# Gated cross-attention block followed by routed and shared expert feed-forward

A Trainium2 kernel in raw Bass, and a series of changes to it. Each change is traced through the code, then its result is given.

The first scope walks 64 batches of 128 rows: layer norm, queries and keys, attention, a tanh-gated residual, a second norm and top-4 routing. SP moves data, Pool builds the stacked query and key operands and the low parts of the split weights, Scalar copies PSUM out and takes the exponentials, and Vector does statistics, maxima and the residual. Batches 0 to 4 and the last ones are unrolled, and the middle ones run in a loop of two batches per turn. The second scope walks 16 tiles of 512 rows through the shared expert while 16 pairs of routed experts are worked in: Pool gathers a pair's rows into `xe`, and its weighted result is added to `out_rows` through `eo`. Inside a scope nothing but semaphores orders the engines; most of their counts name a batch, a tile or a pair.

## The inputs

The reference program's inputs, by name, type and shape:

~~~text
x: float32 [64, 128, 512]
ctx_512: float32 [64, 128, 128]
g_xattn: float32 [1]
g_ffn: float32 [1]
L0_ffn_Wr: float32 [512, 32]
L0_ffn_Wg: float32 [32, 512, 352]
L0_ffn_Wu: float32 [32, 512, 352]
L0_ffn_Wd: float32 [32, 352, 512]
L0_ffn_Wsg: float32 [512, 1408]
L0_ffn_Wsu: float32 [512, 1408]
L0_ffn_Wsd: float32 [1408, 512]
L0_ffn_Wse: float32 [512, 1]
~~~

## The kernel

This version passes the check below. Parts that the changes do not touch are left out, as marked.

~~~python
import concourse.bass as bass
from concourse import mybir
from contextlib import ExitStack
F32 = mybir.dt.float32
F32R = mybir.dt.float32r
U32 = mybir.dt.uint32
I32 = mybir.dt.int32
ALU = mybir.AluOpType
ACT = mybir.ActivationFunctionType
AX = mybir.AxisListType
NB, S, E = 64, 128, 512
NH, NKV, D = 32, 8, 16
G = NH // NKV
KC = E // 128
TOK = NB * S
NE, TOPK, CAP = 32, 4, 64
FE, FS = 352, 1408
FC = FS // 128
EPS = 1e-5
NC = 4
ROW = E + 2 * TOPK
TILE = 512
NT = TOK // TILE
TB = TILE // S
NPAIR = NE // 2
FEC = [(0, 128), (128, 128), (256, FE - 256)]
WCH = FS // (NB // 2)
def wait(eng, sem, value):
    if not isinstance(value, int) or value > 0:
        eng.wait_ge(sem, value)
def alone(eng, sem):
    eng.sem_inc(sem, 1)
# ... lines 33 to 35 left out
    def inc(self, ins, n=1):
        self.at += n
        ins.then_inc(self.sem, n)
    def value(self):
        return self.base + self.at + self.turn
    def wait(self, eng):
        eng.wait_ge(self.sem, self.value())
# ... lines 43 to 61 left out
def build(nc, x, ctx_in, g_xattn, g_ffn, Wr, Wg, Wu, Wd, Wsg, Wsu, Wsd, Wse, out):
    x_t = x
    out_rows = out.rearrange("b s e -> (b s) e")
    xn_dram = nc.dram_tensor("xn_rows", (TOK + 1, ROW), F32, kind="Internal").ap()
    xT_dram = nc.dram_tensor("xn_cols", (KC, 128, TOK), F32, kind="Internal").ap()
    stack = ExitStack()
    with stack:
        def maker(scope):
            def sb(name, shape, dt=F32):
                return scope.enter_context(nc.sbuf_tensor(name, shape, dt))
            def ps(name, shape, dt=F32):
                return scope.enter_context(nc.psum_tensor(name, shape, dt))
            def sem(name):
                return scope.enter_context(nc.semaphore(name))
# ... lines 76 to 86 left out
        WORK = TOK // 4
# ... lines 88 to 92 left out
        with ExitStack() as scope:
# ... lines 94 to 161 left out
            FIRST, LAST = 5, 61
            def iterations(eng, body, count=None):
                for b in range(FIRST):
                    body(Batch((b - 1) // 2, b - 2 * ((b - 1) // 2)))
                start = count.at if count else 0
                with eng.Fori((FIRST - 1) // 2, (LAST - 1) // 2) as pair:
                    if count:
                        count.turn = (pair - (FIRST - 1) // 2) * count.per_turn
                    body(Batch(pair, 1))
                    body(Batch(pair, 2))
                if count:
                    assert count.at - start == count.per_turn, count.at - start
                    count.turn = 0
                    count.at = start + count.per_turn * ((LAST - FIRST) // 2)
                for b in range(LAST, NB + 4):
                    body(Batch((b - 1) // 2, b - 2 * ((b - 1) // 2)))
            def weights_load(B):
                return B.off == 1 and (not isinstance(B.pair, int) or 0 <= B.pair < NB // 2)
            def weights_split(B):
                return B.off == 2 and (not isinstance(B.pair, int) or 0 <= B.pair < NB // 2)
            def w_cols(tensor, pair):
                return tensor[:, :, :, :].rearrange("p w k n -> p (w k) n")[:, :, bass.ts(pair, WCH)]
            block = scope.enter_context(nc.Block())
            @block.sync
            def _(sp):
# ... lines 187 to 196 left out
                def body(B):
                    if isinstance(B.n, int) and B.n == 0:
                        load_in(B)
                        load_in(B + 1)
                        load_in(B + 2)
                    for c in range(NC):
                        m = (B - 1, 3) if c == 0 else (B, c - 1)
                        if m[0].ok:
                            b, cc = m
                            wait(sp, mt_done, 4 * b.n + cc + 1)
                            for g2 in range(2):
                                sp.dma_start(qt[b.par][64 * g2:64 * g2 + 1, cc, :].bitcast(F32),
                                             mt[cc % 2][4 * g2:4 * g2 + 4, :].bitcast(F32)).then_inc(mrow_in[cc % 2], 16)
                        if c == 0:
                            if (B - 1).ok:
                                wait(sp, x2_done, (B - 1).n - 1)
                                sp.dma_start(xres[(B - 1).par][:, :], x_t[(B - 1).n]).then_inc(xres_in[(B - 1).par], 16)
                            if (B - 3).ok:
                                b = B - 3
                                wait(sp, xn_done, b.n + 1)
                                sp.dma_start(xn_dram[bass.ts(b.n, 128), 0:E], xn[b.par][:, :]).then_inc(xn_out[b.par], 16)
                        if c == 1:
                            if (B + 3).ok:
                                load_in(B + 3)
                            if B.ok:
                                wait(sp, pv_mm, 2 * (B.n - 1))
                                if isinstance(B.n, int) and B.n < 2:
                                    sp.wait_ge(pads, 4)
                                sp.dma_start(vals[B.par][:, :, 0:D], ctx_in[B.n].rearrange("t (g d) -> t g d", d=D)).then_inc(v_in[B.par], 16)
                            if (B - 3).ok:
                                b = B - 3
                                wait(sp, xnT_done, b.n + 1)
                                alone(sp, spare_s)
                                sp.dma_start(xT_dram[:, :, bass.ts(b.n, 128)].rearrange("k p t -> p k t"), xnT[b.par][:, :, :]).then_inc(xnT_out[b.par], 16)
                        if c == 2 and (B - 2).ok:
                            b = B - 2
                            wait(sp, x2_done, b.n + 1)
                            sp.dma_start(out_rows[bass.ts(b.n, 128), :], x2[b.par][:, :]).then_inc(x2_out[b.par], 16)
                    if weights_load(B):
                        wait(sp, wlo_done, B.pair)
                        alone(sp, spare_s)
                        for w, src in enumerate((Wsg, Wsu)):
                            sp.dma_start(wst[:, w, :, :], src.rearrange("(k p) n -> p k n", p=128)[:, :, bass.ts(B.pair, WCH)]).then_inc(wst_in, 16)
                    if isinstance(B.n, int) and B.n == LAST:
                        for i in range(2):
                            sp.wait_ge(xnT_out[i], 32)
                        sp.dma_start(x_first[:, :, :], xT_dram[:, :, 0:TILE].rearrange("k p t -> p k t")).then_inc(x_first_in, 16)
# ... lines 244 to 249 left out
            def _(pool):
                nc.gpsimd.memset(ident[:, :], 0.0).then_inc(id0, 1)
                pool.wait_ge(id0, 1)
                nc.gpsimd.affine_select(out=ident[:, :], in_=ident[:, :], compare_op=ALU.not_equal, fill=1.0, base=0,
                                        pattern=[[-1, 128]], channel_multiplier=1).then_inc(consts, 1)
                nc.gpsimd.memset(mhalf[:, :], -0.5).then_inc(id0, 1)
                pool.wait_ge(id0, 2)
                nc.gpsimd.iota(iota_e[:, :], pattern=[[1, NE]], base=0, channel_multiplier=0,
                               allow_small_or_imprecise_dtypes=True).then_inc(id0, 1)
                pool.wait_ge(id0, 3)
                nc.gpsimd.iota(key_of[:, :], pattern=[[-S, NB]], base=TOK, channel_multiplier=-1,
                               allow_small_or_imprecise_dtypes=True).then_inc(id0, 1)
                pool.wait_ge(id0, 4)
                pool.wait_ge(pads, 8)
                chain = Count(pool_chain)
                def inverse_root(b, stat, mv, ve, rs, used, done):
                    pool.wait_ge(stat, b.n + 1)
                    alone(pool, spare_p)
                    chain.inc(nc.gpsimd.tensor_scalar(ve[:, :], mv[b.par][:, 1:2], EPS, None, ALU.add))
                    chain.wait(pool)
                    wait(pool, used, b.n)
                    alone(pool, spare_p)
                    nc.gpsimd.tensor_tensor(rs[:, :], ve[:, :], mhalf[:, :], ALU.pow).then_inc(done, 1)
                def k_stacks(b):
                    pool.wait_ge(kv_in[b.par], 16 * (b.half + 1))
                    wait(pool, k_mm, b.n)
                    alone(pool, spare_p)
                    kin = kv[b.par][:, :].rearrange("p (g d) -> p g d", d=D)
                    nc.gpsimd.tensor_scalar(ks[:, :, 16:32].bitcast(F32R), kin, 1.0, 0.0, ALU.mult, ALU.add)
                    chain.inc(nc.gpsimd.tensor_scalar(ks[:, :, 48:64].bitcast(F32R), kin, 1.0, 0.0, ALU.mult, ALU.add))
                    chain.wait(pool)
                    nc.gpsimd.tensor_tensor(ks[:, :, 32:48], kin, ks[:, :, 16:32], ALU.subtract).then_inc(ks_done, 1)
                def q_stacks(b):
                    pool.wait_ge(qraw_done, b.n + 1)
                    wait(pool, tq_mm, 4 * (b.n - 1))
                    alone(pool, spare_p)
                    def stack(part, g2):
                        return qs[b.par][:, :, :, g2, 16 * part:16 * part + 16]
                    def heads(g2):
                        return qraw[b.par][:, :].rearrange("p (c g i d) -> p c g i d", g=2, i=G, d=D)[:, :, g2, :, :]
                    for part in (1, 2):
                        for g2 in range(2):
                            last = nc.gpsimd.tensor_scalar(stack(part, g2).bitcast(F32R), heads(g2), 1.0, 0.0, ALU.mult, ALU.add)
                    chain.inc(last)
                    chain.wait(pool)
                    for g2 in range(2):
                        last = nc.gpsimd.tensor_tensor(stack(3, g2), heads(g2), stack(1, g2), ALU.subtract)
                    last.then_inc(qs_done, 1)
                def body(B):
                    if isinstance(B.n, int) and B.n == 0:
                        inverse_root(B, stat1, mv1, ve1, rs1, qraw_done, rs1_done)
                        k_stacks(B)
                        q_stacks(B)
                        inverse_root(B + 1, stat1, mv1, ve1, rs1, qraw_done, rs1_done)
                    if (B + 1).ok:
                        k_stacks(B + 1)
                        q_stacks(B + 1)
                    if (B + 2).ok:
                        inverse_root(B + 2, stat1, mv1, ve1, rs1, qraw_done, rs1_done)
                    if (B - 2).ok:
                        inverse_root(B - 2, stat2, mv2, ve2, rs2, xn_done, rs2_done)
                    b = B - 4
                    if b.ok:
                        pool.wait_ge(top_done, b.n + 1)
                        alone(pool, spare_p)
                        nc.gpsimd.tensor_copy(top_val[:, bass.ts(b.n, TOPK)], v8[:, 0:TOPK])
                        nc.gpsimd.tensor_copy(gate_z[:, bass.ts(b.n, 1)], lg[:, NE:NE + 1])
                        nc.gpsimd.tensor_copy(top_idx[:, bass.ts(b.n, TOPK)], idx_f[:, :])
                        nc.gpsimd.tensor_tensor(two_sum[:, :, :], is_top[:, 0:2, :], is_top[:, 2:4, :], ALU.add).then_inc(kept, 1)
                        pool.wait_ge(kept, b.n + 1)
                        alone(pool, spare_p)
                        chain.inc(nc.gpsimd.tensor_tensor(one_sum[:, :], two_sum[:, 0, :], two_sum[:, 1, :], ALU.add))
                        chain.wait(pool)
                        alone(pool, spare_p)
                        nc.gpsimd.tensor_tensor(chosen[:, bass.ts(b.n, 1), :].rearrange("p a e -> p (a e)"), one_sum[:, :],
                                                key_of[:, bass.ts(b.n, 1)].to_broadcast([128, NE]), ALU.mult)
                    if weights_split(B):
                        pool.wait_ge(whi_done, B.pair + 1)
                        alone(pool, spare_p)
                        nc.gpsimd.tensor_tensor(w_cols(wgu_l, B.pair), wst_cols, w_cols(wgu_h, B.pair).bitcast(F32), ALU.subtract).then_inc(wlo_done, 1)
                chain.per_turn = 2 * (1 + 1 + 1 + 1 + 1)
                iterations(pool, body, chain)
            @block.scalar
            def _(act):
                act.wait_ge(g_in, 32)
                nc.scalar.activation(tanh_x[:, :], gx[:, :], ACT.Tanh).then_inc(tanh_done, 1)
                nc.scalar.activation(tanh_f[:, :], gf[:, :], ACT.Tanh).then_inc(tanh_done, 1)
                act.wait_ge(pads, 8)
                def k_evac(b):
                    act.wait_ge(k_mm, b.n + 1)
                    wait(act, p2_mm, 4 * (b.n - 1))
                    nc.scalar.activation(kt[b.par][0:64, :, 0:128], p_pv[0:64, :].rearrange("p (c t) -> p c t", c=NC), ACT.Copy)
                    nc.scalar.activation(kt[b.par][64:128, :, 128:256], p_pv[64:128, :].rearrange("p (c t) -> p c t", c=NC),
                                         ACT.Copy).then_inc(kt_done, 1)
                def q_evac(b, c):
                    act.wait_ge(tq_mm, 4 * b.n + c + 1)
                    wait(act, p2_mm, 4 * (b.n - 2) + c + 1)
                    nc.scalar.activation(qt[b.par][:, c, :], p_tq[:, :], ACT.Copy).then_inc(tq_done, 1)
                def pv_evac(b, s):
                    act.wait_ge(pv_mm, 2 * b.n + s + 1)
                    wait(act, ot_mm, 2 * (b.n - 1) + s + 1)
                    nc.scalar.activation(ot_sb[s][:, :], p_pv[:, :], ACT.Copy).then_inc(pv_done, 1)
                def body(B):
                    if isinstance(B.n, int) and B.n == 0:
                        k_evac(B)
                        q_evac(B, 0)
                    for c in range(NC):
                        b = B - 1
                        if b.ok:
                            act.wait_ge(p2_mm, 4 * b.n + c + 1)
                            wait(act, pv_mm, 2 * (b.n - 1) + c // 2 + 1)
                            nc.scalar.activation(probs[c][:, :], p_exp[:, :, :].rearrange("p a b -> p (a b)"), ACT.Exp,
                                                 scale=float(D) ** -0.5).then_inc(exp_done, 1)
                        if c == 1 and (B - 3).ok:
                            b = B - 3
                            act.wait_ge(xnT_mm, b.n + 1)
                            wait(act, xnT_out[b.par], 16 * b.half)
                            wait(act, lg_mm, b.n - 1)
                            nc.scalar.activation(xnT[b.par][:, :, :].rearrange("p k t -> p (k t)"), p_pv[:, :], ACT.Copy).then_inc(xnT_done, 1)
                        if c == 0 and (B - 2).ok:
                            pv_evac(B - 2, 1)
                        if c == 2 and (B - 1).ok:
                            pv_evac(B - 1, 0)
                        if c == 3 and (B + 1).ok:
                            k_evac(B + 1)
                        if c < 3 and B.ok:
                            q_evac(B, c + 1)
                        if c == 3 and (B + 1).ok:
                            q_evac(B + 1, 0)
                        b, cc = (B - 1, 3) if c == 0 else (B, c - 1)
                        if b.ok:
                            act.wait_ge(mt_mm, 4 * b.n + cc + 1)
                            wait(act, mrow_in[cc % 2], 32 * (2 * b.n + cc // 2))
                            nc.scalar.activation(mt[cc % 2][:, :], p_mt[:, :], ACT.Copy).then_inc(mt_done, 1)
                    if weights_split(B):
                        act.wait_ge(wst_in, 32 * (B.pair + 1))
                        nc.scalar.activation(w_cols(wgu_h, B.pair), wst_cols, ACT.Copy).then_inc(whi_done, 1)
                iterations(act, body)
            @block.vector
            def _(dve):
# ... lines 390 to 405 left out
                def stats(source, st):
                    chain.inc(nc.vector.bn_stats(st[:, :], source))
                    return chain.value()
                def aggregate(b, st, count, mv, done):
                    dve.wait_ge(dve_chain, count)
                    alone(dve, spare_d)
                    nc.vector.bn_aggr(mv[b.par][:, :], st[:, :]).then_inc(done, 1)
                def stats_x(b):
                    dve.wait_ge(x_in[b.par], 16 * (b.half + 1))
                    return stats(xs[b.par][:, :], st1)
                def layer_norm(b, source, mv, rs, ready, target, done):
                    dve.wait_ge(ready, b.n + 1)
                    nc.vector.tensor_scalar(target[b.par][:, :], source[b.par][:, :], mv[b.par][:, 0:1], rs[:, 0:1],
                                            ALU.subtract, ALU.mult).then_inc(done, 1)
                def norm_x(b):
                    wait(dve, qs_done, b.n - 1)
                    layer_norm(b, xs, mv1, rs1, rs1_done, qraw, qraw_done)
                def p_out():
                    return p_ot[:, :].rearrange("p (i q r) -> p i q r", i=G, q=4)
                def invert_sums(b, s):
                    dve.wait_ge(ot_mm, 2 * b.n + s + 1)
                    chain.inc(nc.vector.reciprocal(rec[:, :].rearrange("p (i q) -> p i q", i=G), p_out()[:, :, :, D]))
                    return chain.value()
                def normalise(b, s, count):
# ... lines 430 to 432 left out
                    ov = o_sb[:, 256 * s:256 * s + 256].rearrange("p (q i d) -> p i q d", q=4, i=G)
                    rv = rec[:, :].rearrange("p (i q) -> p i q", i=G).unsqueeze(3).to_broadcast([128, G, 4, D])
                    nc.vector.tensor_tensor(ov, p_out()[:, :, :, 0:D], rv, ALU.mult).then_inc(ot_done, 1)
                def body(B):
                    if isinstance(B.n, int) and B.n == 0:
                        aggregate(B, st1, stats_x(B), mv1, stat1)
                        norm_x(B)
                        aggregate(B + 1, st1, stats_x(B + 1), mv1, stat1)
                    for c in range(NC):
                        if c == 2 and (B - 2).ok:
                            b = B - 2
                            dve.wait_ge(ot_done, 2 * b.n + 2)
                            dve.wait_ge(xres_in[b.par], 16 * (b.half + 1))
                            wait(dve, x2_out[b.par], 16 * b.half)
                            nc.vector.scalar_tensor_tensor(x2[b.par][:, :], o_sb[:, :], tanh_x[:, 0:1], xres[b.par][:, :],
                                                           ALU.mult, ALU.add).then_inc(x2_done, 1)
                        if c == 2 and (B - 4).ok:
                            b = B - 4
# ... lines 451 to 463 left out
                        if B.ok:
                            dve.wait_ge(p1_mm, 4 * B.n + c + 1)
                            wait(dve, mt_mm, 4 * B.n + c - 1)
                            nc.vector.tensor_reduce(negmax[c % 2][:, :].rearrange("p (g i) -> p i g", i=G),
                                                    p_max[:, :, :].rearrange("p a (h g t) -> p (a h) g t", g=2, t=128),
                                                    AX.X, ALU.max, negate=True).then_inc(max_done, 1)
                        if c == 0:
                            if (B + 1).ok:
                                norm_x(B + 1)
                            if (B + 2).ok:
                                x_stats = stats_x(B + 2)
                        if c == 2 and (B - 4).ok:
                            dve.wait_ge(lg_done, (B - 4).n + 1)
                            alone(dve, spare_d)
                            chain.inc(nc.vector.max(v8[:, :], lg[:, 0:NE]))
                            top_count = chain.value()
                        if c == 2 and (B - 2).ok:
# ... lines 481 to 603 left out
        with ExitStack() as scope:
# ... lines 605 to 608 left out
            xh = sb("xh", [128, KC, TILE], F32R)
            xl = sb("xl", [128, KC, TILE], F32R)
            act_f = sb("act_f", [128, TILE])
            hh = [sb(f"hh{i}", [128, TILE], F32R) for i in range(2)]
            hl = [sb(f"hl{i}", [128, TILE], F32R) for i in range(2)]
            xe = sb("xe", [128, ROW])
            eh = sb("eh", [128, FE])
            ehT = sb("ehT", [128, 3, 128])
            eo = sb("eo", [CAP, E])
            cur_idx = sb("cur_idx", [128, 1], U32)
            cur_tok = [sb(f"cur_tok{h}", [CAP, 1], U32) for h in range(2)]
            cur_w = sb("cur_w", [128, 1])
            cur_e = sb("cur_e", [128, 1])
            cur_g = sb("cur_g", [128, TB])
            e_of = sb("e_of", [128, NPAIR])
            weq = sb("weq", [128, TOPK])
            egu = ew[:, :].rearrange("p (h w k f) -> p h w k f", h=2, w=2, k=KC)
            edn = ew[:, 0:2 * 3 * E].rearrange("p (h c n) -> p h c n", h=2, c=3)
            xraw = chosen[:, :, :].rearrange("p b e -> p (b e)").rearrange("p (k t) -> p k t", k=KC)
            xeT = top[:, :, :].rearrange("p a n -> p (a n)").rearrange("p (k t) -> p k t", k=KC)
            y1 = xe[0:CAP, 0:E]
            zeros = xe[0:1, :]
            keys = ew[:, 0:WORK]
            at = [WORK]
            def part(n):
                at[0] += n
                assert at[0] <= 2 * 2 * KC * FE
# ... lines 636 to 651 left out
            ND = len(down_pieces)
# ... lines 653 to 663 left out
            rows_in, rows_out, add_done = sem("rows_in"), sem("rows_out"), sem("add_done")
            edn_in = sem("edn_in")
            xe_in, xeT_mm, xeT_done, eg_mm, eu_mm = sem("xe_in"), sem("xeT_mm"), sem("xeT_done"), sem("eg_mm"), sem("eu_mm")
            esilu_done, eh_done, ehT_mm, ehT_done, ed_mm = sem("esilu_done"), sem("eh_done"), sem("ehT_mm"), sem("ehT_done"), sem("ed_mm")
            eo_in, eo_out, eo_done, y_done = sem("eo_in"), sem("eo_out"), sem("eo_done"), sem("y_done")
            spare_p2, spare_s2 = sem("spare_p2"), sem("spare_s2")
            cur_set, wcur_set, eo_zero = sem("cur_set"), sem("wcur_set"), sem("eo_zero")
            eof_set, weq_done, cur_w_set, cur_e_set = sem("eof_set"), sem("weq_done"), sem("cur_w_set"), sem("cur_e_set")
            class Pair:
                def __init__(self, p, xt, gu, ht, dn):
                    self.p, self.xt, self.gu, self.ht, self.dn = p, xt, gu, ht, dn
            LOOP = (2, NT - 2)
            def tiles(eng, body):
# ... lines 677 to 684 left out
            def is_first(i):
                return isinstance(i, int) and i == 0
            block = scope.enter_context(nc.Block())
            @block.sync
            def _(sp):
                def load_gate_up(p):
                    for h in range(2):
                        for w, src in enumerate((Wg, Wu)):
                            sp.dma_start(egu[:, h, w, :, :], src[2 * p + h].rearrange("(k p) f -> p k f", p=128)).then_inc(egu_in, 16)
                def load_x(i):
                    sp.dma_start(xraw[:, :, :], xT_dram[:, :, bass.ts(i, TILE)].rearrange("k p t -> p k t")).then_inc(xraw_in, 16)
                def load_rows(i):
                    sp.dma_start(rows[:, :, :], out_rows[bass.ts(i, TILE), :].rearrange("(j p) n -> p j n", p=128)).then_inc(rows_in, 16)
                def load_down(j):
                    wait(sp, dlo_done, j - 1)
                    sp.dma_start(wraw[j % 2][:, 0:down_pieces[j][1]].rearrange("p (c n) -> p c n", n=E),
                                 down_pieces[j][0]).then_inc(wraw_in[j % 2], 16)
                def body(i, pairs):
                    if is_first(i):
                        load_down(0)
                        load_down(1)
                        sp.wait_ge(zeros_set, 1)
                        sp.dma_start(xn_dram[TOK:TOK + 1, :], zeros).then_inc(route_out, 16)
                        sp.wait_ge(key_mm, 1)
                        load_x(1)
                        sp.wait_ge(xlo_done, KC)
                        load_rows(0)
                        for j in range(2, ND):
                            load_down(j)
                        sp.wait_ge(route_done, 1)
                        sp.dma_start(xn_dram[0:TOK, E:ROW].rearrange("(b t) c -> t b c", t=S), route[:, :, :]).then_inc(route_out, 16)
                        sp.wait_ge(route_out, 32)
                        sp.wait_ge(dlo_done, ND)
                        sp.wait_ge(slots_done, 1)
                        load_gate_up(0)
                    elif not is_last(i):
                        sp.wait_ge(xlo_done, KC * i + KC)
                        load_x(i + 1)
                    for e in pairs:
                        sp.wait_ge(eu_mm, e.p + 1)
                        for h in range(2):
                            sp.dma_start(edn[:, h, 0:2, :], Wd[2 * e.p + h][0:256, :].rearrange("(c p) n -> p c n", p=128)).then_inc(edn_in, 16)
                            sp.dma_start(edn[0:FE - 256, h, 2, :], Wd[2 * e.p + h][256:FE, :]).then_inc(edn_in, 16)
                        sp.wait_ge(ed_mm, e.p + 1)
                        if not is_last(i):
                            load_gate_up(e.p + 1)
                    if pairs:
                        sp.wait_ge(eo_out, 32 * (pairs[-1].p + 1))
                        load_rows(i)
                    if is_last(i):
                        for j in range(TB):
                            sp.wait_ge(add_done, TB * i + j + 1)
                            sp.dma_start(out_rows[TILE * i + 128 * j:TILE * i + 128 * j + 128, :], rows[:, j, :]).then_inc(rows_out, 16)
                        sp.wait_ge(rows_out, 16 * (i + TB))
                    else:
                        sp.wait_ge(add_done, TB * i + TB)
                        sp.dma_start(out_rows[bass.ts(i, TILE), :].rearrange("(j p) n -> p j n", p=128), rows[:, :, :]).then_inc(rows_out, 16)
                        sp.wait_ge(rows_out, 16 * (i + 1))
                        alone(sp, spare_s2)
                tiles(sp, body)
            @block.gpsimd
            def _(pool):
                nc.gpsimd.memset(zeros, 0.0).then_inc(zeros_set, 1)
                nc.gpsimd.memset(eo[:, :], 0.0).then_inc(eo_zero, 1)
                for h in range(2):
                    if h == 0:
                        pool.wait_ge(eo_zero, 1)
                    else:
                        pool.wait_ge(eof_set, 1)
                    nc.gpsimd.iota(e_of[CAP * h:CAP * h + CAP, :], pattern=[[2, NPAIR]], base=h, channel_multiplier=0,
                                   allow_small_or_imprecise_dtypes=True).then_inc(eof_set, 1)
                pool.wait_ge(eof_set, 2)
                for j in range(ND):
                    pool.wait_ge(dhi_done, j + 1)
                    nc.gpsimd.tensor_tensor(down_pieces[j][3], wraw[j % 2][:, 0:down_pieces[j][1]], down_pieces[j][2].bitcast(F32),
                                            ALU.subtract).then_inc(dlo_done, 1)
                pool.wait_ge(route_out, 32)
                pool.wait_ge(slots_done, 1)
                def expert(p, rows_before):
                    wait(pool, xeT_mm, p)
                    wait(pool, eo_done, 2 * p)
                    alone(pool, spare_p2)
                    nc.gpsimd.tensor_copy(cur_idx[:, :], slot_idx[:, bass.ts(p, 1)])
                    for h in range(2):
                        last = nc.gpsimd.tensor_copy(cur_tok[h][:, :], half_tok[:, h, bass.ts(p, 1)])
                    last.then_inc(cur_set, 1)
                    pool.wait_ge(cur_set, p + 1)
                    alone(pool, spare_p2)
                    nc.gpsimd.indirect_dma_start(out=xe[:, :], out_offset=None, in_=xn_dram,
                                                 in_offset=bass.IndirectOffsetOnAxis(ap=cur_idx[:, 0:1], axis=0)).then_inc(xe_in, 16)
                    pool.wait_ge(rows_out, 16 * rows_before)
                    alone(pool, spare_p2)
                    for h in range(2):
                        nc.gpsimd.indirect_dma_start(out=eo[:, :], out_offset=None, in_=out_rows,
                                                     in_offset=bass.IndirectOffsetOnAxis(ap=cur_tok[h][:, 0:1], axis=0),
                                                     bounds_check=TOK - 1, oob_is_err=False).then_inc(eo_in, 16)
                        pool.wait_ge(eo_done, 2 * p + h + 1)
                        alone(pool, spare_p2)
                        nc.gpsimd.indirect_dma_start(out=out_rows, out_offset=bass.IndirectOffsetOnAxis(ap=cur_tok[h][:, 0:1], axis=0),
                                                     in_=eo[:, :], in_offset=None,
                                                     bounds_check=TOK - 1, oob_is_err=False).then_inc(eo_out, 16)
                        pool.wait_ge(eo_out, 32 * p + 16 * h + 16)
                        alone(pool, spare_p2)
                expert(0, 1)
                with pool.Fori(1, NT - 2) as p:
                    expert(p, p + 1)
                expert(NT - 2, NT - 2)
                expert(NT - 1, NT - 1)
            @block.scalar
            def _(act):
                def split_x(i, source):
                    for k in range(KC):
                        nc.scalar.activation(xh[:, k, :], source[:, k, :], ACT.Copy).then_inc(xhi_done, 1)
                def split_down(j):
                    act.wait_ge(wraw_in[j % 2], 16 * (j // 2 + 1))
                    nc.scalar.activation(down_pieces[j][2], wraw[j % 2][:, 0:down_pieces[j][1]], ACT.Copy).then_inc(dhi_done, 1)
                def body(i, pairs):
                    if is_first(i):
                        split_x(0, x_first)
                        act.wait_ge(key_mm, 1)
                        for q in range(4):
                            nc.scalar.activation(keys[:, 512 * q:512 * q + 512], acc[:, q, :], ACT.Copy).then_inc(key_done, 1)
                        act.wait_ge(dv_done, 1)
                        nc.scalar.activation(route[:, :, TOPK:2 * TOPK], dv[:, :, :], ACT.Exp).then_inc(ew_done, 1)
                        nc.scalar.activation(ez, zc, ACT.Exp, scale=-1.0).then_inc(ew_done, 1)
                        split_down(0)
                    for f in range(FC):
                        act.wait_ge(g_mm, FC * i + f + 1)
                        wait(act, hl_done, FC * i + f)
                        nc.scalar.activation(act_f[:, :], p_g[:, :], ACT.Silu).then_inc(silu_done, 1)
                        if is_first(i) and f % 2 == 0 and f // 2 + 1 < ND:
                            split_down(f // 2 + 1)
                        for e in pairs:
                            if f == e.xt:
                                act.wait_ge(xeT_mm, e.p + 1)
                                nc.scalar.activation(xeT[:, :, :].rearrange("p k t -> p (k t)"), p_x[:, :], ACT.Copy).then_inc(xeT_done, 1)
                            if f == e.gu:
                                act.wait_ge(eg_mm, e.p + 1)
                                nc.scalar.activation(eh[:, :], p_y[:, 0:FE], ACT.Silu).then_inc(esilu_done, 1)
                            if f == e.ht:
                                act.wait_ge(ehT_mm, e.p + 1)
                                nc.scalar.activation(ehT[:, 0:2, :], p_y[:, 0:256].rearrange("p (c t) -> p c t", c=2), ACT.Copy)
                                nc.scalar.activation(ehT[0:FE - 256, 2, :], p_y[0:FE - 256, 256:384], ACT.Copy).then_inc(ehT_done, 1)
                    if not is_last(i):
                        act.wait_ge(xraw_in, 16 * (i + 1))
                        act.wait_ge(u_mm, FC * i + FC)
                        split_x(i + 1, xraw)
                tiles(act, body)
            @block.vector
            def _(dve):
# ... lines 835 to 838 left out
                def split_x(i, source):
                    for k in range(KC):
                        dve.wait_ge(xhi_done, KC * i + k + 1)
                        nc.vector.tensor_tensor(xl[:, k, :], source[:, k, :], xh[:, k, :].bitcast(F32), ALU.subtract).then_inc(xlo_done, 1)
                def route_start():
                    tv = top_val.rearrange("p (b k) -> p b k", k=TOPK)
                    nc.vector.tensor_scalar(zc, gate_z[:, :], -87.0, None, ALU.max)
                    nc.vector.tensor_tensor(dv[:, :, :], tv, tv[:, :, 0:1].to_broadcast([128, NB, TOPK]), ALU.subtract).then_inc(dv_done, 1)
                    nc.vector.tensor_copy(route[:, :, 0:TOPK], top_idx.rearrange("p (b k) -> p b k", k=TOPK))
                def route_weights():
# ... lines 849 to 852 left out
                    nc.vector.tensor_tensor(route[:, :, TOPK:2 * TOPK], route[:, :, TOPK:2 * TOPK],
                                            wrec.unsqueeze(2).to_broadcast([128, NB, TOPK]), ALU.mult).then_inc(route_done, 1)
                    link(nc.vector.tensor_scalar(ez, ez, 1.0, None, ALU.add))
                    link(nc.vector.reciprocal(zc, ez))
# ... lines 857 to 865 left out
                def route_step(f):
# ... lines 867 to 877 left out
                    if f == 9:
                        for r in range(4, 8):
                            merge_eight(r)
                        nc.vector.tensor_scalar(toks, firsts, -1.0, float(TOK), ALU.mult, ALU.add).then_inc(toks_done, 1)
                    if f == 10:
                        dve.wait_ge(tok_mm, 1)
                        link(nc.vector.tensor_copy(halves[:, :, :], p_y[0:CAP, 0:NE].rearrange("c (i h) -> c h i", h=2)))
                        chain.inc(nc.vector.tensor_copy(half_tok[:, :, :], halves[:, :, :]))
                        for h in range(2):
                            chain.inc(nc.vector.tensor_copy(slot_idx[CAP * h:CAP * h + CAP, :], halves[:, h, :]))
                        chain.wait(dve)
                        nc.vector.tensor_copy(cur_e[:, :], e_of[:, 0:1]).then_inc(slots_done, 1)
                dve.wait_ge(eof_set, 2)
                def body(i, pairs):
                    if is_first(i):
                        split_x(0, x_first)
                        route_start()
                    for f in range(FC):
                        dve.wait_ge(silu_done, FC * i + f + 1)
                        dve.wait_ge(u_mm, FC * i + f + 1)
                        nc.vector.tensor_tensor(act_f[:, :], p_u[:, :], act_f[:, :], ALU.mult).then_inc(h_done, 1)
                        dve.wait_ge(h_done, FC * i + f + 1)
                        wait(dve, dn_mm, FC * i + max(f - 1, 0))
                        nc.vector.tensor_copy(hr(hh, f)[:, :], act_f[:, :]).then_inc(hh_done, 1)
                        dve.wait_ge(hh_done, FC * i + f + 1)
                        nc.vector.tensor_tensor(hr(hl, f)[:, :], act_f[:, :], hr(hh, f)[:, :].bitcast(F32), ALU.subtract).then_inc(hl_done, 1)
                        if is_first(i):
                            route_step(f)
                        for e in pairs:
                            p = e.p
                            if f == e.gu:
                                dve.wait_ge(esilu_done, p + 1)
                                dve.wait_ge(eu_mm, p + 1)
                                nc.vector.tensor_tensor(eh[:, :], p_x[:, 0:FE], eh[:, :], ALU.mult).then_inc(eh_done, 1)
                                nc.vector.tensor_copy(cur_e[:, :], e_of[:, bass.ts(p, 1)]).then_inc(cur_e_set, 1)
                            if f == e.dn - 1:
                                dve.wait_ge(cur_e_set, p + 1)
                                dve.wait_ge(xe_in, 16 * (p + 1))
                                nc.vector.tensor_scalar(weq[:, :], xe[:, E:E + TOPK], cur_e[:, 0:1], None, ALU.is_equal).then_inc(weq_done, 1)
                                dve.wait_ge(weq_done, 2 * p + 1)
                                nc.vector.tensor_tensor(weq[:, :], weq[:, :], xe[:, E + TOPK:ROW], ALU.mult).then_inc(weq_done, 1)
                                dve.wait_ge(weq_done, 2 * p + 2)
                                nc.vector.tensor_reduce(cur_w[:, :], weq[:, :], AX.X, ALU.add).then_inc(cur_w_set, 1)
                            if f == e.dn:
                                dve.wait_ge(cur_w_set, p + 1)
                                dve.wait_ge(ed_mm, p + 1)
                                dve.wait_ge(eo_in, 32 * p + 16)
                                nc.vector.scalar_tensor_tensor(eo[:, :], p_x[0:CAP, :], cur_w[0:CAP, 0:1], eo[:, :], ALU.mult, ALU.add).then_inc(eo_done, 1)
                                nc.vector.tensor_scalar(y1, p_x[CAP:2 * CAP, :], cur_w[CAP:2 * CAP, 0:1], None, ALU.mult).then_inc(y_done, 1)
                            if f == e.dn + 2:
                                dve.wait_ge(y_done, p + 1)
                                dve.wait_ge(eo_in, 32 * p + 32)
                                nc.vector.tensor_tensor(eo[:, :], y1, eo[:, :], ALU.add).then_inc(eo_done, 1)
                        if f == FC - 1:
                            nc.vector.tensor_copy(cur_g[:, :], gate_s[:, bass.ts(i, TB)]).then_inc(wcur_set, 1)
                    if not is_last(i):
                        split_x(i + 1, xraw)
                    dve.wait_ge(rows_in, 16 * (i + 1))
                    dve.wait_ge(wcur_set, i + 1)
                    if not is_last(i):
                        dve.wait_ge(dn_mm, FC * i + FC)
                    for j in range(TB):
                        if is_last(i):
                            dve.wait_ge(acc_mm, j + 1)
                        nc.vector.scalar_tensor_tensor(rows[:, j, :], acc[:, j, :], cur_g[:, j:j + 1], rows[:, j, :],
                                                       ALU.mult, ALU.add).then_inc(add_done, 1)
# ... lines 944 to 1021 left out
_INS = ['x', 'ctx_512', 'g_xattn', 'g_ffn', 'L0_ffn_Wr', 'L0_ffn_Wg', 'L0_ffn_Wu', 'L0_ffn_Wd', 'L0_ffn_Wsg', 'L0_ffn_Wsu',
        'L0_ffn_Wsd', 'L0_ffn_Wse']
_OUTS = [((NB, S, E), 'float32')]
def kernel(**inputs):
# ... lines 1026 to 1031 left out
    for name in _INS:
        a = _np.ascontiguousarray(inputs[name])
        arrays[f"in_{name}_dram"] = a
        args.append(nc.dram_tensor(f"in_{name}_dram", a.shape, _mybir.dt.from_np(a.dtype), kind="ExternalInput").ap())
    for i, (shape, dtype) in enumerate(_OUTS):
        dt = _mybir.dt.from_np(_np.dtype(dtype))
        args.append(nc.dram_tensor(f"out_{i}_dram", shape, dt, kind="ExternalOutput").ap())
# ... lines 1039 to 1043 left out
~~~

## The check

Each version is built for the chip and then run in the instruction-level simulator with its race detector on. The run must end, and the outputs must be finite and agree with the reference within bounds. A version can fail by a data race (a PSUM bank conflict among them), a semaphore race, a deadlock, NaN or inf, wrong values, a read of memory that it has not written, or a refusal by the build. The simulator fills memory that was never written with NaN and refuses most reads of bytes that still belong to an earlier tile.

## Change 1, to the kernel above

~~~diff
--- before.py
+++ after.py
@@ -612,8 +612,10 @@
             hh = [sb(f"hh{i}", [128, TILE], F32R) for i in range(2)]
             hl = [sb(f"hl{i}", [128, TILE], F32R) for i in range(2)]
             xe = sb("xe", [128, ROW])
-            eh = sb("eh", [128, FE])
-            ehT = sb("ehT", [128, 3, 128])
+            ebuf = sb("ebuf", [128, FE + 3 * 128])
+            eh = ebuf[:, 0:FE]
+            ehT = ebuf[:, FE:FE + 3 * 128].rearrange("p (c t) -> p c t", c=3)
+            y1 = ebuf[0:CAP, 0:E]
             eo = sb("eo", [CAP, E])
             cur_idx = sb("cur_idx", [128, 1], U32)
             cur_tok = [sb(f"cur_tok{h}", [CAP, 1], U32) for h in range(2)]
@@ -626,7 +628,6 @@
             edn = ew[:, 0:2 * 3 * E].rearrange("p (h c n) -> p h c n", h=2, c=3)
             xraw = chosen[:, :, :].rearrange("p b e -> p (b e)").rearrange("p (k t) -> p k t", k=KC)
             xeT = top[:, :, :].rearrange("p a n -> p (a n)").rearrange("p (k t) -> p k t", k=KC)
-            y1 = xe[0:CAP, 0:E]
             zeros = xe[0:1, :]
             keys = ew[:, 0:WORK]
             at = [WORK]
@@ -667,6 +668,7 @@
             esilu_done, eh_done, ehT_mm, ehT_done, ed_mm = sem("esilu_done"), sem("eh_done"), sem("ehT_mm"), sem("ehT_done"), sem("ed_mm")
             eo_in, eo_out, eo_done, y_done = sem("eo_in"), sem("eo_out"), sem("eo_done"), sem("y_done")
             spare_p2, spare_s2 = sem("spare_p2"), sem("spare_s2")
+            idx_set = sem("idx_set")
             cur_set, wcur_set, eo_zero = sem("cur_set"), sem("wcur_set"), sem("eo_zero")
             eof_set, weq_done, cur_w_set, cur_e_set = sem("eof_set"), sem("weq_done"), sem("cur_w_set"), sem("cur_e_set")
             class Pair:
~~~

The change places eh, ehT and y1 in one new buffer, ebuf, so that y1 lies over eh and part of ehT instead of over xe, and declares a semaphore idx_set. Two things are to be checked: whether each write of y1 follows the last reads of eh and ehT for its pair, and whether the next pair's writes to ebuf follow the read of y1 into eo.

`y1 = ebuf[0:CAP, 0:E]` covers partitions 0 to 63 and columns 0 to 511: all 352 columns of `eh` and the first 160 of `ehT`. Vector's write of `y1` stands behind `dve.wait_ge(ed_mm, p + 1)`, the wait that hands it the finished down product in `p_x`. That product is made from `ehT`, and Scalar filled `ehT` only after `act.wait_ge(ehT_mm, e.p + 1)`, when the transposes had finished with `eh`. The write of `y1` therefore follows the last reads of both.

`y1` is read at `f == e.dn + 2` by the add that gives the pair's second `eo_done` increment. Pool opens each later pair with `wait(pool, xeT_mm, p)` and `wait(pool, eo_done, 2 * p)`; the latter asks for two increments for every earlier pair. Only then come `cur_idx`, `cur_set` and the gather into `xe`.

Scalar's first write to `ebuf` for that later pair is `eh`, behind `act.wait_ge(eg_mm, e.p + 1)`, and the gate product is computed from the rows so gathered. The read of `y1` has ended by then. `idx_set` is declared and not yet used.

Verdict: it passes the check.

Result: the version passed the check.

## Change 2, to the kernel above

~~~diff
--- before.py
+++ after.py
@@ -270,6 +270,12 @@
                     wait(pool, used, b.n)
                     alone(pool, spare_p)
                     nc.gpsimd.tensor_tensor(rs[:, :], ve[:, :], mhalf[:, :], ALU.pow).then_inc(done, 1)
+                def norm_x(b):
+                    pool.wait_ge(rs1_done, b.n + 1)
+                    wait(pool, qs_done, b.n - 1)
+                    alone(pool, spare_p)
+                    nc.gpsimd.tensor_scalar(qraw[b.par][:, :], xs[b.par][:, :], mv1[b.par][:, 0:1], rs1[:, 0:1],
+                                            ALU.subtract, ALU.mult).then_inc(qraw_done, 1)
                 def k_stacks(b):
                     pool.wait_ge(kv_in[b.par], 16 * (b.half + 1))
                     wait(pool, k_mm, b.n)
@@ -298,6 +304,7 @@
                 def body(B):
                     if isinstance(B.n, int) and B.n == 0:
                         inverse_root(B, stat1, mv1, ve1, rs1, qraw_done, rs1_done)
+                        norm_x(B)
                         k_stacks(B)
                         q_stacks(B)
                         inverse_root(B + 1, stat1, mv1, ve1, rs1, qraw_done, rs1_done)
~~~

The change adds a norm_x function to the Pool block and calls it for batch 0, between inverse_root and k_stacks. Two things are to be checked: whether qraw_done gets exactly one increment per batch, so that each count its waiters use names the right batch, and whether every write to qraw[0] is ordered against the other writes and reads of that buffer.

Vector's prologue for batch 0 already calls `norm_x(B)`, which writes `qraw[0]` through `layer_norm` and increments `qraw_done`. The diff leaves that call in place, and Pool's new function adds its own `.then_inc(qraw_done, 1)` for batch 0. Batch 0 counts twice and every other batch once, 65 increments for 64 batches. `q_stacks` has `pool.wait_ge(qraw_done, b.n + 1)`; for batch 1 that is 2, which batch 0 alone now supplies. Pool can then read `qraw[1]` before Vector has normalised batch 1.

The writes of `qraw[0]` collide before that. Pool's `inverse_root` raises `rs1_done` to 1. Vector waits with `dve.wait_ge(ready, b.n + 1)` and Pool with `pool.wait_ge(rs1_done, b.n + 1)`, both for 1. The other wait in each function is on `qs_done` with `b.n - 1`, which is -1 and skipped.

One increment releases both engines, and neither waits for the other. Vector and Pool write all of `qraw[0]` unordered, a data race. It is met first because `q_stacks(B + 1)` stands later in Pool's program.

Verdict: it fails with a data race.

Result: the version failed with a data race.

~~~text
RaceCondition: Single-core race (core 0)
WRITE(qraw0) without proper synchronization with prior op WRITE(qraw0) which is DVE instruction #13, but this WRITE is only synchronized with DVE instructions through #12.
Prior Instruction I-1657 : DVE TensorScalarPtr wait:S[rs1_done]>=1 out=[dt.float32@qraw0_set:[[512, 128], [1, 512]]] in=[dt.float32@xs0_set:[[512, 128], [1, 512]], dt.float32@mv1_0_set:[[2, 128], [1, 1]], dt.float32@rs1_set:[[1, 128], [1, 1]]] op0=AluOpType.subtract reverse0=False op1=AluOpType.mult reverse1=False apply_transpose=False is_tensor_scalar_addr=False is_scalar_tensor_tensor=False is_tensor_tensor_scan=False negate_second_output=False  update:S[qraw_done]++1
[cut]
~~~

## Change 3, on top of change 1

~~~diff
--- before.py
+++ after.py
@@ -308,6 +308,10 @@
                         inverse_root(B + 2, stat1, mv1, ve1, rs1, qraw_done, rs1_done)
                     if (B - 2).ok:
                         inverse_root(B - 2, stat2, mv2, ve2, rs2, xn_done, rs2_done)
+                    if weights_split(B):
+                        pool.wait_ge(whi_done, B.pair + 1)
+                        alone(pool, spare_p)
+                        nc.gpsimd.tensor_tensor(w_cols(wgu_l, B.pair), wst_cols, w_cols(wgu_h, B.pair).bitcast(F32), ALU.subtract).then_inc(wlo_done, 1)
                     b = B - 4
                     if b.ok:
                         pool.wait_ge(top_done, b.n + 1)
@@ -323,10 +327,6 @@
                         alone(pool, spare_p)
                         nc.gpsimd.tensor_tensor(chosen[:, bass.ts(b.n, 1), :].rearrange("p a e -> p (a e)"), one_sum[:, :],
                                                 key_of[:, bass.ts(b.n, 1)].to_broadcast([128, NE]), ALU.mult)
-                    if weights_split(B):
-                        pool.wait_ge(whi_done, B.pair + 1)
-                        alone(pool, spare_p)
-                        nc.gpsimd.tensor_tensor(w_cols(wgu_l, B.pair), wst_cols, w_cols(wgu_h, B.pair).bitcast(F32), ALU.subtract).then_inc(wlo_done, 1)
                 chain.per_turn = 2 * (1 + 1 + 1 + 1 + 1)
                 iterations(pool, body, chain)
             @block.scalar
@@ -762,11 +762,16 @@
                                             ALU.subtract).then_inc(dlo_done, 1)
                 pool.wait_ge(route_out, 32)
                 pool.wait_ge(slots_done, 1)
-                def expert(p, rows_before):
+                def gather_x(p):
                     wait(pool, xeT_mm, p)
-                    wait(pool, eo_done, 2 * p)
+                    wait(pool, cur_w_set, p)
                     alone(pool, spare_p2)
-                    nc.gpsimd.tensor_copy(cur_idx[:, :], slot_idx[:, bass.ts(p, 1)])
+                    nc.gpsimd.tensor_copy(cur_idx[:, :], slot_idx[:, bass.ts(p, 1)]).then_inc(idx_set, 1)
+                    pool.wait_ge(idx_set, p + 1)
+                    alone(pool, spare_p2)
+                    nc.gpsimd.indirect_dma_start(out=xe[:, :], out_offset=None, in_=xn_dram,
+                                                 in_offset=bass.IndirectOffsetOnAxis(ap=cur_idx[:, 0:1], axis=0)).then_inc(xe_in, 16)
+                def expert(p, rows_before, more):
                     for h in range(2):
                         last = nc.gpsimd.tensor_copy(cur_tok[h][:, :], half_tok[:, h, bass.ts(p, 1)])
                     last.then_inc(cur_set, 1)
@@ -787,11 +792,12 @@
                                                      bounds_check=TOK - 1, oob_is_err=False).then_inc(eo_out, 16)
                         pool.wait_ge(eo_out, 32 * p + 16 * h + 16)
                         alone(pool, spare_p2)
-                expert(0, 1)
+                gather_x(0)
+                expert(0, 1, True)
                 with pool.Fori(1, NT - 2) as p:
-                    expert(p, p + 1)
-                expert(NT - 2, NT - 2)
-                expert(NT - 1, NT - 1)
+                    expert(p, p + 1, True)
+                expert(NT - 2, NT - 2, True)
+                expert(NT - 1, NT - 1, False)
             @block.scalar
             def _(act):
                 def split_x(i, source):
@@ -822,6 +828,7 @@
                                 nc.scalar.activation(xeT[:, :, :].rearrange("p k t -> p (k t)"), p_x[:, :], ACT.Copy).then_inc(xeT_done, 1)
                             if f == e.gu:
                                 act.wait_ge(eg_mm, e.p + 1)
+                                wait(act, eo_done, 2 * e.p)
                                 nc.scalar.activation(eh[:, :], p_y[:, 0:FE], ACT.Silu).then_inc(esilu_done, 1)
                             if f == e.ht:
                                 act.wait_ge(ehT_mm, e.p + 1)
@@ -889,11 +896,11 @@
                             chain.inc(nc.vector.tensor_copy(slot_idx[CAP * h:CAP * h + CAP, :], halves[:, h, :]))
                         chain.wait(dve)
                         nc.vector.tensor_copy(cur_e[:, :], e_of[:, 0:1]).then_inc(slots_done, 1)
-                dve.wait_ge(eof_set, 2)
                 def body(i, pairs):
                     if is_first(i):
                         split_x(0, x_first)
                         route_start()
+                        dve.wait_ge(eof_set, 2)
                     for f in range(FC):
                         dve.wait_ge(silu_done, FC * i + f + 1)
                         dve.wait_ge(u_mm, FC * i + f + 1)
~~~

The change moves weights_split earlier in the Pool body, defines gather_x and calls it once before expert(0, 1, True), gives expert a parameter more, and changes waits on Scalar and Vector. Two things are to be checked: whether cur_idx holds pair p's slots at every gather into xe, and whether xe_in reaching 16 * (p + 1) means that pair p's rows are in xe with no other gather pending.

`gather_x` now holds the copy from `slot_idx` into `cur_idx`, and the diff calls it once, as `gather_x(0)`. `expert` no longer makes that copy and never uses `more`, yet it keeps its own indirect DMA into `xe` through `cur_idx[:, 0:1]`. All 16 runs of `expert` therefore gather with pair 0's slots, and pairs 1 to 15 would work on the wrong rows.

Each gather adds 16 to `xe_in`, so pair 0 alone raises it to 32, while Vector's `dve.wait_ge(xe_in, 16 * (p + 1))` asks for 16. Between the two gathers Pool has the `cur_tok` copies, `pool.wait_ge(cur_set, p + 1)`, a count of those copies, and an `alone`, which just increments. Nothing there waits on `xe_in`. The page "DMA: Bandwidth & Descriptors" of the Trainium skill states that sharing a queue and engine does not order two DMAs' writes; the completion semaphore does.

Both gathers write all of `xe`, so the second races with the first. This comes in `expert(0, 1, True)`, ahead of any wrong row. On a chip these two would bring the same bytes; the stale `cur_idx` would do harm in pairs 1 to 15.

Verdict: it fails with a data race.

Result: the version failed with a data race.

~~~text
RaceCondition: Single-core race (core 0)
WRITE(xe) without proper synchronization with prior op WRITE(xe) that updates xe_in to 16, but this WRITE only waited on xe_in >= 0. Both are SDMA packets (numbered per (queue, engine) ring, over the whole run, in the order their producers registered them): prior is packets on SWDGE queue 0 (qPoolDynamic) engines 0,1,2,3,4,5,6,7,8,9,10,11,12,13,14,15 (#0 on engine 0); current is packets on SWDGE queue 0 (qPoolDynamic) engines 0,1,2,3,4,5,6,7,8,9,10,11,12,13,14,15 (#1 on engine 0): same ring (engine 0), but no packet from #0 up to (not including) #1 carries DMB or WB, and a bit on the later pac [cut]
[cut]
~~~

## Change 4, on top of change 1

This one passes the check and is taken as given; later changes start from it.

~~~diff
--- before.py
+++ after.py
@@ -308,6 +308,10 @@
                         inverse_root(B + 2, stat1, mv1, ve1, rs1, qraw_done, rs1_done)
                     if (B - 2).ok:
                         inverse_root(B - 2, stat2, mv2, ve2, rs2, xn_done, rs2_done)
+                    if weights_split(B):
+                        pool.wait_ge(whi_done, B.pair + 1)
+                        alone(pool, spare_p)
+                        nc.gpsimd.tensor_tensor(w_cols(wgu_l, B.pair), wst_cols, w_cols(wgu_h, B.pair).bitcast(F32), ALU.subtract).then_inc(wlo_done, 1)
                     b = B - 4
                     if b.ok:
                         pool.wait_ge(top_done, b.n + 1)
@@ -323,10 +327,6 @@
                         alone(pool, spare_p)
                         nc.gpsimd.tensor_tensor(chosen[:, bass.ts(b.n, 1), :].rearrange("p a e -> p (a e)"), one_sum[:, :],
                                                 key_of[:, bass.ts(b.n, 1)].to_broadcast([128, NE]), ALU.mult)
-                    if weights_split(B):
-                        pool.wait_ge(whi_done, B.pair + 1)
-                        alone(pool, spare_p)
-                        nc.gpsimd.tensor_tensor(w_cols(wgu_l, B.pair), wst_cols, w_cols(wgu_h, B.pair).bitcast(F32), ALU.subtract).then_inc(wlo_done, 1)
                 chain.per_turn = 2 * (1 + 1 + 1 + 1 + 1)
                 iterations(pool, body, chain)
             @block.scalar
@@ -762,24 +762,28 @@
                                             ALU.subtract).then_inc(dlo_done, 1)
                 pool.wait_ge(route_out, 32)
                 pool.wait_ge(slots_done, 1)
-                def expert(p, rows_before):
+                def gather_x(p):
                     wait(pool, xeT_mm, p)
-                    wait(pool, eo_done, 2 * p)
+                    wait(pool, cur_w_set, p)
                     alone(pool, spare_p2)
-                    nc.gpsimd.tensor_copy(cur_idx[:, :], slot_idx[:, bass.ts(p, 1)])
+                    nc.gpsimd.tensor_copy(cur_idx[:, :], slot_idx[:, bass.ts(p, 1)]).then_inc(idx_set, 1)
+                    pool.wait_ge(idx_set, p + 1)
+                    alone(pool, spare_p2)
+                    nc.gpsimd.indirect_dma_start(out=xe[:, :], out_offset=None, in_=xn_dram,
+                                                 in_offset=bass.IndirectOffsetOnAxis(ap=cur_idx[:, 0:1], axis=0)).then_inc(xe_in, 16)
+                def expert(p, rows_before, more):
                     for h in range(2):
                         last = nc.gpsimd.tensor_copy(cur_tok[h][:, :], half_tok[:, h, bass.ts(p, 1)])
                     last.then_inc(cur_set, 1)
                     pool.wait_ge(cur_set, p + 1)
-                    alone(pool, spare_p2)
-                    nc.gpsimd.indirect_dma_start(out=xe[:, :], out_offset=None, in_=xn_dram,
-                                                 in_offset=bass.IndirectOffsetOnAxis(ap=cur_idx[:, 0:1], axis=0)).then_inc(xe_in, 16)
                     pool.wait_ge(rows_out, 16 * rows_before)
                     alone(pool, spare_p2)
                     for h in range(2):
                         nc.gpsimd.indirect_dma_start(out=eo[:, :], out_offset=None, in_=out_rows,
                                                      in_offset=bass.IndirectOffsetOnAxis(ap=cur_tok[h][:, 0:1], axis=0),
                                                      bounds_check=TOK - 1, oob_is_err=False).then_inc(eo_in, 16)
+                        if h == 0 and more:
+                            gather_x(p + 1)
                         pool.wait_ge(eo_done, 2 * p + h + 1)
                         alone(pool, spare_p2)
                         nc.gpsimd.indirect_dma_start(out=out_rows, out_offset=bass.IndirectOffsetOnAxis(ap=cur_tok[h][:, 0:1], axis=0),
@@ -787,11 +791,12 @@
                                                      bounds_check=TOK - 1, oob_is_err=False).then_inc(eo_out, 16)
                         pool.wait_ge(eo_out, 32 * p + 16 * h + 16)
                         alone(pool, spare_p2)
-                expert(0, 1)
+                gather_x(0)
+                expert(0, 1, True)
                 with pool.Fori(1, NT - 2) as p:
-                    expert(p, p + 1)
-                expert(NT - 2, NT - 2)
-                expert(NT - 1, NT - 1)
+                    expert(p, p + 1, True)
+                expert(NT - 2, NT - 2, True)
+                expert(NT - 1, NT - 1, False)
             @block.scalar
             def _(act):
                 def split_x(i, source):
@@ -822,6 +827,7 @@
                                 nc.scalar.activation(xeT[:, :, :].rearrange("p k t -> p (k t)"), p_x[:, :], ACT.Copy).then_inc(xeT_done, 1)
                             if f == e.gu:
                                 act.wait_ge(eg_mm, e.p + 1)
+                                wait(act, eo_done, 2 * e.p)
                                 nc.scalar.activation(eh[:, :], p_y[:, 0:FE], ACT.Silu).then_inc(esilu_done, 1)
                             if f == e.ht:
                                 act.wait_ge(ehT_mm, e.p + 1)
@@ -889,11 +895,11 @@
                             chain.inc(nc.vector.tensor_copy(slot_idx[CAP * h:CAP * h + CAP, :], halves[:, h, :]))
                         chain.wait(dve)
                         nc.vector.tensor_copy(cur_e[:, :], e_of[:, 0:1]).then_inc(slots_done, 1)
-                dve.wait_ge(eof_set, 2)
                 def body(i, pairs):
                     if is_first(i):
                         split_x(0, x_first)
                         route_start()
+                        dve.wait_ge(eof_set, 2)
                     for f in range(FC):
                         dve.wait_ge(silu_done, FC * i + f + 1)
                         dve.wait_ge(u_mm, FC * i + f + 1)
~~~

## Change 5, on top of change 4

~~~diff
--- before.py
+++ after.py
@@ -270,6 +270,12 @@
                     wait(pool, used, b.n)
                     alone(pool, spare_p)
                     nc.gpsimd.tensor_tensor(rs[:, :], ve[:, :], mhalf[:, :], ALU.pow).then_inc(done, 1)
+                def norm_x(b):
+                    pool.wait_ge(rs1_done, b.n + 1)
+                    wait(pool, qs_done, b.n - 1)
+                    alone(pool, spare_p)
+                    nc.gpsimd.tensor_scalar(qraw[b.par][:, :], xs[b.par][:, :], mv1[b.par][:, 0:1], rs1[:, 0:1],
+                                            ALU.subtract, ALU.mult).then_inc(qraw_done, 1)
                 def k_stacks(b):
                     pool.wait_ge(kv_in[b.par], 16 * (b.half + 1))
                     wait(pool, k_mm, b.n)
@@ -298,14 +304,17 @@
                 def body(B):
                     if isinstance(B.n, int) and B.n == 0:
                         inverse_root(B, stat1, mv1, ve1, rs1, qraw_done, rs1_done)
+                        norm_x(B)
                         k_stacks(B)
                         q_stacks(B)
                         inverse_root(B + 1, stat1, mv1, ve1, rs1, qraw_done, rs1_done)
+                        norm_x(B + 1)
                     if (B + 1).ok:
                         k_stacks(B + 1)
                         q_stacks(B + 1)
                     if (B + 2).ok:
                         inverse_root(B + 2, stat1, mv1, ve1, rs1, qraw_done, rs1_done)
+                        norm_x(B + 2)
                     if (B - 2).ok:
                         inverse_root(B - 2, stat2, mv2, ve2, rs2, xn_done, rs2_done)
                     if weights_split(B):
@@ -412,6 +421,7 @@
                     nc.vector.bn_aggr(mv[b.par][:, :], st[:, :]).then_inc(done, 1)
                 def stats_x(b):
                     dve.wait_ge(x_in[b.par], 16 * (b.half + 1))
+                    wait(dve, stat1, b.n)
                     return stats(xs[b.par][:, :], st1)
                 def layer_norm(b, source, mv, rs, ready, target, done):
                     dve.wait_ge(ready, b.n + 1)
@@ -467,11 +477,8 @@
                             nc.vector.tensor_reduce(negmax[c % 2][:, :].rearrange("p (g i) -> p i g", i=G),
                                                     p_max[:, :, :].rearrange("p a (h g t) -> p (a h) g t", g=2, t=128),
                                                     AX.X, ALU.max, negate=True).then_inc(max_done, 1)
-                        if c == 0:
-                            if (B + 1).ok:
-                                norm_x(B + 1)
-                            if (B + 2).ok:
-                                x_stats = stats_x(B + 2)
+                        if c == 0 and (B + 2).ok:
+                            x_stats = stats_x(B + 2)
                         if c == 2 and (B - 4).ok:
                             dve.wait_ge(lg_done, (B - 4).n + 1)
                             alone(dve, spare_d)
~~~

The change adds a Pool norm_x, called after each inverse_root on stat1, drops Vector's norm_x(B + 1) call at c == 0, and makes stats_x wait on stat1. Two things are to be checked: whether each batch's qraw is written by one engine with one qraw_done increment, and whether xs and mv1 are overwritten only after Pool's norm_x has read them.

Pool's `norm_x` now runs for batch 0, batch 1 and every `B + 2`, so all 64 batches, each with one `.then_inc(qraw_done, 1)`. On Vector the diff drops `norm_x(B + 1)` at `c == 0`, but the `norm_x(B)` of the batch 0 prologue, between the two `aggregate` calls, stays. Batch 0 has two writers and two increments.

For `qraw[0]` Vector waits with `dve.wait_ge(ready, b.n + 1)`, where `ready` is `rs1_done`, and Pool with `pool.wait_ge(rs1_done, b.n + 1)`; both ask for 1. Each function's wait on `qs_done` has the value -1 and is skipped. One increment from `inverse_root` releases both engines, and nothing orders one write against the other. This is a data race on `qraw[0]`.

For `xs` and `mv1`, the new `wait(dve, stat1, b.n)` counts Vector's own aggregates and says nothing of Pool's reads. What reports those is `qraw_done`, and with batch 0 counted twice it reaches b + 1 once batches 0 to b - 1 are normalised. The count no longer covers batch b's reads. The surplus arises from the two batch 0 writes, so their collision is met first.

Verdict: it fails with a data race.

Result: the version failed with a data race.

~~~text
RaceCondition: Single-core race (core 0)
WRITE(qraw0) without proper synchronization with prior op WRITE(qraw0) which is DVE instruction #13, but this WRITE is only synchronized with DVE instructions through #12.
Prior Instruction I-1692 : DVE TensorScalarPtr wait:S[rs1_done]>=1 out=[dt.float32@qraw0_set:[[512, 128], [1, 512]]] in=[dt.float32@xs0_set:[[512, 128], [1, 512]], dt.float32@mv1_0_set:[[2, 128], [1, 1]], dt.float32@rs1_set:[[1, 128], [1, 1]]] op0=AluOpType.subtract reverse0=False op1=AluOpType.mult reverse1=False apply_transpose=False is_tensor_scalar_addr=False is_scalar_tensor_tensor=False is_tensor_tensor_scan=False negate_second_output=False  update:S[qraw_done]++1
[cut]
~~~
